# Demodulated linear layer, then capacity-limited top-2 expert feed-forward added to x

A Trainium2 kernel in raw Bass, and a series of changes to it. Each change is traced through the code, then its result is given.

The kernel first runs 16 groups of 512 rows: PE transposes x and multiplies it by the weight, DVE applies the per-batch factors and chooses two experts per token, ACT stores the rows to `hidden`, and the pool scatters token number and gate into `table`. SP copies x to `out` meanwhile and then loads the table into `table_sb`. In the second phase each expert gets a run-time number of 256-slot blocks; the pool gathers a block's rows from `hidden`, PE transposes and multiplies them with float32r high and low parts, ACT applies the gelu, DVE adds the bias and applies the gate, and the pool adds the result into `out` by an accumulating indirect DMA. Every hand-over between engines is a counted semaphore, and `t_done`, `gathered`, `h_open`, `h_ready`, `y_ready` and `y_free` pace the block loops.

## The inputs

The reference program's inputs, by name, type and shape:

~~~text
x: float32 [128, 64, 256]
cond_1024: float32 [128, 256]
L0_cond_weight: float32 [256, 256]
L0_ffn_wr: float32 [8, 256]
L0_ffn_w1: float32 [8, 256, 1024]
L0_ffn_b1: float32 [8, 1024]
L0_ffn_w2: float32 [8, 1024, 256]
L0_ffn_b2: float32 [8, 256]
~~~

## The kernel

This version passes the check below.

~~~python
from contextlib import ExitStack
import numpy as np
import concourse.bass as bass
from concourse import mybir
F32 = mybir.dt.float32
F32R = mybir.dt.float32r
BF16 = mybir.dt.bfloat16
I32 = mybir.dt.int32
ALU = mybir.AluOpType
ACT = mybir.ActivationFunctionType
AX_X = mybir.AxisListType.X
P = 128
B, S, D = 128, 64, 256
E, F, TOP_K = 8, 1024, 2
T = B * S
CAP = max(8, int(max(1, T * TOP_K // E) * 1.25))
KC = D // P
FC = F // P
EPS = 1e-8
TILES = 4
ROWS = TILES * P
GROUPS = T // ROWS
GB = ROWS // S
SUBS = 2
SLOTS = SUBS * P
BLOCKS = CAP // SLOTS
LEAST = 3
TILES_E = CAP // P
COLS = E * TILES_E + SUBS
TABLE = P * COLS
RING = 4
OPEN = 2
assert CAP % SLOTS == 0 and ROWS == 512 and T % (4 * ROWS) == 0
WCOLS = KC * F
PIECE = 512
PIECES = 2 * WCOLS // PIECE
NO_SLOT = float(1 << 22)
BIG = 3.0e38
def build(nc, x, cond, w, wr_t, w1, b1_t, w2, b2, ident, tri, expert_low, slot_base, token_ids,
          plan_consts, empty_table, out):
    hidden = nc.dram_tensor("hidden", [T + P, D], F32, kind="Internal").ap()
    table = nc.dram_tensor("table", [TABLE, 2], I32, kind="Internal").ap()
    x_rows = x.rearrange("b s d -> (b s) d").rearrange("(g j p) d -> g p j d", j=TILES, p=P)
    out_rows = out[0:T, :].rearrange("(g j p) d -> g p j d", j=TILES, p=P)
    hidden_rows = hidden[0:T, :].rearrange("(g j p) d -> g p j d", j=TILES, p=P)
    table_rows = table.rearrange("(p c) v -> p c v", p=P)
    w1_rows = w1.rearrange("e (k p) f -> e p k f", p=P)
    w2_rows = w2.rearrange("e (c p) d -> e p c d", p=P)
    with ExitStack() as ctx:
        def sb(name, shape, dt=F32):
            return ctx.enter_context(nc.sbuf_tensor("sb_" + name, shape, dt))
        def sem(name):
            return ctx.enter_context(nc.semaphore(name))
        bank = [ctx.enter_context(nc.psum_tensor(f"bank{i}", [P, 512], F32)) for i in range(8)]
        ident_sb = sb("ident", [P, P])
        tri_f = sb("tri_f", [P, P])
        tri_sb = sb("tri", [P, P], BF16)
        ones_sb = sb("ones", [P, P], BF16)
        low_sb = sb("expert_low", [P, E])
        base_sb = sb("slot_base", [P, E])
        ids_sb = sb("ids", [P, T // P], I32)
        cond_sb = sb("cond", [P, D])
        w_sb = sb("w", [P, KC, D])
        wsq_sb = sb("wsq", [P, KC, D])
        wr_sb = sb("wr", [P, KC, E])
        b1_sb = sb("b1", [P, E * FC])
        b2_sb = sb("b2", [P, E * D])
        warm_sb = sb("warm", [P, 1])
        b1_now = [sb(f"b1_now{u}", [P, FC]) for u in range(2)]
        zero_sb = sb("zero", [P, D])
        plan_sb = sb("plan_consts", [P, BLOCKS + (E + 1) * E])
        steps_e = sb("steps_e", [P, E, BLOCKS])
        count_e = sb("count_e", [P, E + 1])
        sums_e = sb("sums_e", [P, E + 1, E])
        before_e = sb("before_e", [P, E + 1])
        plan_f = sb("plan_f", [P, E + 1])
        plan = sb("plan", [P, 2 * (E + 1)], I32)
        ys_t = sb("ys_t", [P, KC, B])
        ysq_t = sb("ysq_t", [P, KC, B])
        var_t = sb("var_t", [P, KC * B])
        root_t = sb("root_t", [P, KC * B])
        tmp_t = sb("tmp_t", [P, KC * B])
        d_t = sb("d_t", [P, KC, B])
        x_sb = [sb(f"x{u}", [P, TILES, D]) for u in range(2)]
        xs_t = sb("xs_t", [P, KC, ROWS])
        hid_t = sb("hid_t", [P, KC, ROWS])
        hid_sb = [sb(f"hid{u}", [P, TILES, D]) for u in range(2)]
        RE = [P, TILES, E]
        logits = sb("logits", RE)
        rest = sb("rest", RE)
        hit = sb("hit", RE)
        first = sb("first", RE)
        second = sb("second", RE)
        mask = sb("mask", RE, BF16)
        before = sb("before", [P, TILES + 1, E], BF16)
        slot_e = sb("slot_e", RE)
        over = sb("over", RE)
        top = sb("top", [P, 2, TILES])
        low = sb("low", [P, 2, TILES])
        gap = sb("gap", [P, TILES])
        ratio = sb("ratio", [P, TILES])
        total = sb("total", [P, TILES])
        picked = sb("picked", [P, 2, TILES, E])
        slot_of = sb("slot_of", [P, 2, TILES], I32)
        low_bits = sb("low_bits", [P, 2, TILES], I32)
        high_bits = sb("high_bits", [P, 2, TILES], I32)
        slots = [sb(f"slots{u}", [P, 2, TILES], I32) for u in range(2)]
        pay = [sb(f"pay{u}", [P, 2, TILES, 2], I32) for u in range(2)]
        w_raw = sb("w_raw", [P, 2 * WCOLS])
        w_hi = [sb(f"w_hi{u}", [P, 2 * WCOLS], F32R) for u in range(2)]
        w_lo = [sb(f"w_lo{u}", [P, 2 * WCOLS], F32R) for u in range(2)]
        table_sb = sb("table", [P, COLS, 2], I32)
        gather_ids = sb("gather_ids", [P, SUBS], I32)
        add_ids = sb("add_ids", [P, SUBS], I32)
        ids_ring = sb("ids_ring", [P, 4 * SUBS], I32)
        xg = sb("xg", [P, SUBS, D])
        XT = KC * SLOTS
        xt_hi = sb("xt_hi", [P, XT], F32R)
        xt_lo = sb("xt_lo", [P, XT], F32R)
        h_raw = [sb(f"h_raw{i}", [P, SLOTS]) for i in range(RING)]
        h_hi = [sb(f"h_hi{i}", [P, SLOTS], F32R) for i in range(RING)]
        h_lo = [sb(f"h_lo{i}", [P, SLOTS], F32R) for i in range(RING)]
        y_sb = [sb(f"y{s}", [P, D]) for s in range(SUBS)]
        first_in = sem("first_in")
        const_in = sem("const_in")
        late_in = sem("late_in")
        table_empty = sem("table_empty")
        pad_zero = sem("pad_zero")
        set_dve = sem("set_dve")
        set_pe = sem("set_pe")
        set_act = sem("set_act")
        w_loaded = sem("w_loaded")
        x_loaded = [sem(f"x_loaded{u}") for u in range(2)]
        hid_stored = [sem(f"hid_stored{u}") for u in range(2)]
        scattered = [sem(f"scattered{u}") for u in range(2)]
        out_written = sem("out_written")
        added = sem("added")
        y_free = sem("y_free")
        t_done = sem("t_done")
        xs_ready = sem("xs_ready")
        m_done = sem("m_done")
        hid_ready = sem("hid_ready")
        l_done = sem("l_done")
        back_done = sem("back_done")
        hid_copied = sem("hid_copied")
        step = sem("step")
        chain = sem("chain")
        mask_ready = sem("mask_ready")
        pos_done = sem("pos_done")
        gap_ready = sem("gap_ready")
        ratio_ready = sem("ratio_ready")
        pay_ready = sem("pay_ready")
        pool_paced = sem("pool_paced")
        sp_paced = sem("sp_paced")
        bias_now = sem("bias_now")
        totals_done = sem("totals_done")
        plan_step = sem("plan_step")
        plan_ready = sem("plan_ready")
        table_loaded = sem("table_loaded")
        gather_listed = sem("gather_listed")
        add_listed = sem("add_listed")
        gathered = sem("gathered")
        w_hi_done = sem("w_hi_done")
        w_lo_done = sem("w_lo_done")
        xt_hi_done = sem("xt_hi_done")
        xt_ready = sem("xt_ready")
        xt_used = sem("xt_used")
        h_open = sem("h_open")
        gelu_done = sem("gelu_done")
        h_ready = sem("h_ready")
        y_done = sem("y_done")
        y_biased = sem("y_biased")
        y_ready = sem("y_ready")
        CONSTS = 5
        SPLIT_AT = (2, 3, 4, 5)
        assert PIECES == 2 * len(SPLIT_AT) and LEAST > 2 and BLOCKS < 16
        y_bank = [bank[2], bank[3]]
        h_bank = bank[4:8]
        out_filled = 16 * (1 + GROUPS)
        PEEL = 4
        def plan_of(eng, e):
            both = eng.value_load(plan[0:1, bass.ds(e, 1)], min_val=0)
            before = both // 16
            return before, before + both % 16 + LEAST
        def all_blocks(eng, less=0):
            at = less * (E + 1) + E
            return eng.value_load(plan[0:1, at:at + 1], min_val=16 * (E - less) * LEAST) // 16
        block = ctx.enter_context(nc.Block())
        @block.sync
        def _(sp):
            sp.dma_start(cond_sb[:, :], cond).then_inc(first_in, 16)
            sp.dma_start(ident_sb[:, :], ident).then_inc(first_in, 16)
            sp.dma_start(w_sb[:, :, :], w.rearrange("(k p) o -> p k o", p=P)).then_inc(first_in, 16)
            sp.dma_start(x_sb[1][:, :, :], x_rows[1, :, :, :]).then_inc(x_loaded[1], 16)
            sp.dma_start(table, empty_table).then_inc(table_empty, 16)
            sp.wait_ge(set_dve, 1)
            sp.dma_start(hidden[T:T + P, :], zero_sb[:, :]).then_inc(pad_zero, 16)
            sp.dma_start(out[T:T + P, :], zero_sb[:, :]).then_inc(out_written, 16)
            def load_weights(e):
                sp.dma_start(w_raw[:, 0:WCOLS].rearrange("p (k f) -> p k f", k=KC),
                             w1_rows[e, :, :, :]).then_inc(w_loaded, 16)
                sp.dma_start(w_raw[:, WCOLS:2 * WCOLS].rearrange("p (c d) -> p c d", c=FC),
                             w2_rows[e, :, :, :]).then_inc(w_loaded, 16)
            load_weights(0)
            def stage1(g, u, t, refill=True):
                sp.wait_ge(x_loaded[u], 16 * (t + 1))
                sp.dma_start(out_rows[g, :, :, :], x_sb[u][:, :, :]).then_inc(out_written, 16)
                if refill:
                    sp.wait_ge(out_written, 16 * (g + 2))
                    sp.sem_inc(sp_paced)
                    sp.wait_ge(t_done, g + 1)
                    sp.dma_start(x_sb[u][:, :, :], x_rows[g + 2, :, :, :]).then_inc(x_loaded[u], 16)
            with sp.Fori(0, GROUPS // 2 - 1) as t:
                for u in range(2):
                    stage1(t * 2 + u, u, t)
            for g in range(GROUPS - 2, GROUPS):
                stage1(g, g % 2, g // 2, refill=False)
            for u in range(2):
                sp.wait_ge(scattered[u], 16 * 2 * TILES * (GROUPS // 2))
            sp.dma_start(table_sb[:, :, :], table_rows).then_inc(table_loaded, 16)
            with sp.Fori(0, E) as e:
                sp.wait_ge(w_lo_done, PIECES * (e + 1))
                load_weights((e + 1) % E)
            sp.wait_ge(plan_ready, 1)
            n_all = all_blocks(sp)
            sp.wait_ge(added, n_all * (16 * SUBS))
            sp.sem_inc(sp_paced)
            sp.wait_ge(w_loaded, 32 * (E + 1))
            sp.wait_ge(gathered, n_all * (16 * SUBS) + 16 * SUBS)
            sp.sem_inc(sp_paced)
        @block.gpsimd
        def _(pool):
            pool.wait_ge(table_empty, 16)
            def scatter(g, u, t):
                pool.wait_ge(pay_ready, g + 1)
                pool.sem_inc(pool_paced)
                for j in range(TILES):
                    for c in range(TOP_K):
                        pool.indirect_dma_start(
                            table, bass.IndirectOffsetOnAxis(slots[u][:, c, j:j + 1], axis=0),
                            pay[u][:, c, j, :], None, bounds_check=TABLE - 1, oob_is_err=False,
                        ).then_inc(scattered[u], 16)
            with pool.Fori(0, GROUPS // 2) as t:
                for u in range(2):
                    scatter(t * 2 + u, u, t)
            def gather():
                for s in range(SUBS):
                    pool.indirect_dma_start(
                        xg[:, s, :], None, hidden,
                        bass.IndirectOffsetOnAxis(gather_ids[:, s:s + 1], axis=0),
                    ).then_inc(gathered, 16)
            def list_block(k, tile):
                ids = table_sb[:, bass.ds(tile, SUBS), 0]
                pool.tensor_copy(gather_ids[:, :], ids)
                pool.tensor_copy(ids_ring[:, bass.ds((k % 4) * SUBS, SUBS)], ids).then_inc(gather_listed, 1)
            def add_tile(b, s):
                pool.indirect_dma_start(
                    out, bass.IndirectOffsetOnAxis(add_ids[:, s:s + 1], axis=0),
                    y_sb[s][:, :], None, compute_op=ALU.add,
                ).then_inc(added, 16)
            def add_landed(b, s):
                pool.wait_ge(added, b * (16 * SUBS) + 16 * (s + 1))
                pool.sem_inc(y_free)
            def begin_adds(b):
                pool.wait_ge(y_ready, b * SUBS + 1)
                pool.sem_inc(pool_paced)
                pool.tensor_copy(add_ids[:, :], ids_ring[:, bass.ds((b % 4) * SUBS, SUBS)]).then_inc(add_listed, 1)
                pool.wait_ge(add_listed, b + 1)
                pool.sem_inc(pool_paced)
                add_tile(b, 0)
            def end_adds(b):
                add_landed(b, 0)
                pool.wait_ge(y_ready, b * SUBS + 2)
                pool.sem_inc(pool_paced)
                add_tile(b, 1)
                add_landed(b, 1)
            def one_block(b, tile):
                k = b + 3
                begin_adds(b)
                pool.wait_ge(t_done, GROUPS + k)
                pool.sem_inc(pool_paced)
                list_block(k, tile)
                pool.wait_ge(gather_listed, k + 1)
                pool.sem_inc(pool_paced)
                gather()
                end_adds(b)
            pool.wait_ge(pad_zero, 16)
            for u in range(2):
                pool.wait_ge(hid_stored[u], 16 * (GROUPS // 2))
            pool.sem_inc(y_free, SUBS)
            pool.wait_ge(table_loaded, 16)
            for k in range(3):
                if k > 0:
                    pool.wait_ge(t_done, GROUPS + k)
                list_block(k, k * SUBS)
                pool.wait_ge(gather_listed, k + 1)
                gather()
            pool.wait_ge(out_written, out_filled)
            pool.wait_ge(plan_ready, 1)
            _, end = plan_of(pool, 0)
            with pool.Fori(0, end - 3) as b:
                one_block(b, (b + 3) * SUBS)
            with pool.Fori(1, E) as e:
                both = pool.value_load(plan[0:1, bass.ds(e + (E + 1), 1)], min_val=0)
                start = both // 16
                with pool.Fori(start, start + both % 16 + LEAST) as b:
                    one_block(b, e * TILES_E + (b - start) * SUBS)
            rest = all_blocks(pool, less=1)
            one_block(rest, E * TILES_E)
            for i in (1, 2):
                begin_adds(rest + i)
                end_adds(rest + i)
        @block.tensor
        def _(pe):
            def transpose_x(u, count):
                pe.wait_ge(x_loaded[u], count)
                for k in range(KC):
                    for j in range(TILES):
                        mm = pe.transpose(bank[k][:, j * P:(j + 1) * P], x_sb[u][:, j, k * P:(k + 1) * P],
                                          ident_sb[:, :])
                mm.then_inc(t_done, 1)
            pe.wait_ge(first_in, 16 * 3)
            for k in range(KC):
                last = pe.transpose(bank[7][:, k * P:(k + 1) * P], cond_sb[:, k * P:(k + 1) * P], ident_sb[:, :])
            last.then_inc(set_pe, 1)
            transpose_x(0, 16)
            pe.wait_ge(set_dve, 6)
            for o in range(KC):
                for k in range(KC):
                    last = pe.matmul(bank[6][:, o * B:(o + 1) * B], wsq_sb[:, k, o * P:(o + 1) * P],
                                     ysq_t[:, k, :], start=(k == 0), stop=(k == KC - 1))
            last.then_inc(set_pe, 1)
            def positions(g):
                pe.wait_ge(mask_ready, g + 1)
                pe.matmul(bank[7][:, 0:TILES * E], tri_sb[:, :], mask[:, :, :].rearrange("p j e -> p (j e)"),
                          start=True, stop=False)
                pe.matmul(bank[7][:, 0:TILES * E], ones_sb[:, :],
                          before[:, 0:TILES, :].rearrange("p j e -> p (j e)"),
                          start=False, stop=True).then_inc(pos_done, 1)
            def stage1(g, u, t, more=True):
                pe.wait_ge(xs_ready, KC * (g + 1))
                for o in range(KC):
                    for k in range(KC):
                        mm = pe.matmul(bank[2 + o][:, :], w_sb[:, k, o * P:(o + 1) * P], xs_t[:, k, :],
                                       start=(k == 0), stop=(k == KC - 1))
                    mm.then_inc(m_done, 1)
                if not (isinstance(g, int) and g == 0):
                    positions(g - 1)
                if more:
                    transpose_x(1 - u, 16 * (t + u + 1))
                pe.wait_ge(hid_ready, KC * (g + 1))
                for j in range(TILES):
                    for k in range(KC):
                        mm = pe.matmul(bank[6][:, j * E:(j + 1) * E], hid_t[:, k, j * P:(j + 1) * P],
                                       wr_sb[:, k, :], start=(k == 0), stop=(k == KC - 1))
                mm.then_inc(l_done, 1)
                if not (isinstance(g, int) and g == 0):
                    pe.wait_ge(hid_copied, 2 * g)
                for j in range(TILES):
                    for k in range(KC):
                        mm = pe.transpose(bank[4 + j // 2][:, (j % 2) * D + k * P:(j % 2) * D + (k + 1) * P],
                                          hid_t[:, k, j * P:(j + 1) * P], ident_sb[:, :])
                mm.then_inc(back_done, 1)
            for g in range(2):
                stage1(g, g, 0)
            with pe.Fori(1, GROUPS // 2 - 1) as t:
                for u in range(2):
                    stage1(t * 2 + u, u, t)
            for g in range(GROUPS - 2, GROUPS):
                stage1(g, g % 2, g // 2, more=(g < GROUPS - 1))
            positions(GROUPS - 1)
            pe.matmul(bank[6][:, 0:E], ones_sb[:, :], before[:, TILES, :], start=True, stop=True)\
                .then_inc(totals_done, 1)
            def transpose_block(b):
                pe.wait_ge(gathered, b * (16 * SUBS) + 16 * SUBS)
                for k in range(KC):
                    for s in range(SUBS):
                        mm = pe.transpose(bank[0][:, k * SLOTS + s * P:k * SLOTS + (s + 1) * P],
                                          xg[:, s, k * P:(k + 1) * P], ident_sb[:, :])
                mm.then_inc(t_done, 1)
            def first_product(u, f):
                h = h_bank[f % RING][:, 0:SLOTS]
                for k in range(KC):
                    cols = slice(k * F + f * P, k * F + (f + 1) * P)
                    rows = slice(k * SLOTS, (k + 1) * SLOTS)
                    pe.matmul(h, w_hi[u][:, cols], xt_hi[:, rows], start=(k == 0), stop=False)
                    pe.matmul(h, w_hi[u][:, cols], xt_lo[:, rows], start=False, stop=False)
                    mm = pe.matmul(h, w_lo[u][:, cols], xt_hi[:, rows], start=False, stop=(k == KC - 1))
                if f == FC - 1:
                    mm.then_inc(xt_used, 1)
                if f < RING:
                    mm.then_inc(h_open, 1)
            def second_product(u, f):
                cols = slice(WCOLS + f * D, WCOLS + (f + 1) * D)
                for s in range(SUBS):
                    hi = h_hi[f % RING][:, s * P:(s + 1) * P]
                    lo = h_lo[f % RING][:, s * P:(s + 1) * P]
                    y = y_bank[s][:, 0:D]
                    pe.matmul(y, hi, w_hi[u][:, cols], start=(f == 0), stop=False)
                    pe.matmul(y, hi, w_lo[u][:, cols], start=False, stop=False)
                    mm = pe.matmul(y, lo, w_hi[u][:, cols], start=False, stop=(f == FC - 1))
                    if f == FC - 1:
                        mm.then_inc(y_done, 1)
                if f < FC - RING:
                    mm.then_inc(h_open, 1)
            def one_block(u, u_next, b, weights=None):
                first_product(u, 2)
                first_product(u, 3)
                transpose_block(b + 1)
                pe.wait_ge(h_ready, b * FC + 1)
                first_product(u, 4)
                pe.wait_ge(h_ready, b * FC + 2)
                second_product(u, 0)
                first_product(u, 5)
                second_product(u, 1)
                pe.wait_ge(h_ready, b * FC + 4)
                first_product(u, 6)
                second_product(u, 2)
                first_product(u, 7)
                second_product(u, 3)
                pe.wait_ge(h_ready, b * FC + 6)
                second_product(u, 4)
                second_product(u, 5)
                if weights is not None:
                    pe.wait_ge(w_lo_done, weights)
                pe.wait_ge(xt_ready, b + 2)
                first_product(u_next, 0)
                pe.wait_ge(h_ready, b * FC + 8)
                second_product(u, 6)
                first_product(u_next, 1)
                second_product(u, 7)
            transpose_block(0)
            pe.wait_ge(w_lo_done, PIECES)
            pe.wait_ge(xt_ready, 1)
            for f in range(OPEN):
                first_product(0, f)
            pe.wait_ge(plan_ready, 1)
            with pe.Fori(0, E // 2) as pair:
                for u in range(2):
                    start, end = plan_of(pe, pair * 2 + u)
                    with pe.Fori(start, end - 1) as b:
                        one_block(u, u, b)
                    one_block(u, 1 - u, end - 1, PIECES * (pair * 2 + u + 2))
        @block.scalar
        def _(act):
            act.dma_start(x_sb[0][:, :, :], x_rows[0, :, :, :]).then_inc(x_loaded[0], 16)
            act.dma_start(wr_sb[:, :, :], wr_t.rearrange("(k p) e -> p k e", p=P)).then_inc(const_in, 16)
            for tile, src in ((low_sb, expert_low), (tri_f, tri), (base_sb, slot_base), (ids_sb, token_ids)):
                act.dma_start(tile[:, :], src).then_inc(const_in, 16)
            act.wait_ge(set_dve, 7)
            act.activation(root_t[:, :], var_t[:, :], ACT.Sqrt).then_inc(set_act, 1)
            def split_piece(u, i, n_loaded):
                if i == 0:
                    act.wait_ge(w_loaded, n_loaded)
                cols = slice(i * PIECE, (i + 1) * PIECE)
                act.copy(w_hi[u][:, cols], w_raw[:, cols]).then_inc(w_hi_done, 1)
            def stage1(g, u, t):
                act.wait_ge(back_done, g + 1)
                if not (isinstance(t, int) and t == 0):
                    act.wait_ge(hid_stored[u], 16 * t)
                for h in range(2):
                    act.copy(hid_sb[u][:, 2 * h:2 * h + 2, :].rearrange("p j d -> p (j d)"),
                             bank[4 + h][:, :]).then_inc(hid_copied, 1)
                act.wait_ge(hid_copied, 2 * (g + 1))
                act.dma_start(hidden_rows[g, :, :, :], hid_sb[u][:, :, :]).then_inc(hid_stored[u], 16)
                act.wait_ge(gap_ready, g + 1)
                act.activation(ratio[:, :], gap[:, :], ACT.Exp).then_inc(ratio_ready, 1)
            for g in range(2):
                stage1(g, g, 0)
            with act.Fori(1, GROUPS // 2) as t:
                for u in range(2):
                    stage1(t * 2 + u, u, t)
            def split_rows():
                act.copy(xt_hi[:, :], bank[0][:, :]).then_inc(xt_hi_done, 1)
            for i in range(PIECES):
                split_piece(0, i, 32)
            for tile, src in ((plan_sb, plan_consts), (b1_sb, b1_t),
                              (b2_sb, b2.rearrange("e d -> (e d)").partition_broadcast(P))):
                act.dma_start(tile[:, :], src).then_inc(late_in, 16)
            act.wait_ge(late_in, 16 * 3)
            act.activation(warm_sb[:, :], zero_sb[:, 0:1], ACT.Gelu_apprx_tanh)
            act.wait_ge(t_done, GROUPS + 1)
            split_rows()
            act.wait_ge(plan_ready, 1)
            def gelu(u, b, f):
                act.wait_ge(h_open, b * FC + (f + 1))
                for h in (h_raw, h_hi):
                    ins = act.activation(h[f % RING][:, :], h_bank[f % RING][:, 0:SLOTS], ACT.Gelu_apprx_tanh,
                                         bias=b1_now[u][:, f:f + 1])
                ins.then_inc(gelu_done, 1)
            def one_block(u, e, b, piece0):
                for f in range(FC):
                    gelu(u, b, f)
                    if f == 6:
                        act.wait_ge(xt_used, b + 1)
                        split_rows()
                    if piece0 is not None and f in SPLIT_AT:
                        split_piece(1 - u, piece0 + SPLIT_AT.index(f), 32 * (e + 2))
            with act.Fori(0, E // 2) as pair:
                for u in range(2):
                    e = pair * 2 + u
                    act.copy(b1_now[u][:, :], b1_sb[:, bass.ds(e * FC, FC)]).then_inc(bias_now, 1)
                    act.wait_ge(bias_now, e + 1)
                    start, end = plan_of(act, e)
                    for j in range(2):
                        one_block(u, e, start + j, j * len(SPLIT_AT))
                    with act.Fori(start + 2, end) as b:
                        one_block(u, e, b, None)
            n_all = all_blocks(act)
            for f in range(2):
                gelu(0, n_all, f)
        @block.vector
        def _(dve):
            def by_batch(tile, k, g):
                return tile[:, k, bass.ds(g * GB, GB)].unsqueeze(2).to_broadcast([P, GB, S])
            def scale_x(g):
                dve.wait_ge(t_done, g + 1)
                for k in range(KC):
                    dve.tensor_tensor(xs_t[:, k, :].rearrange("p (b s) -> p b s", s=S),
                                      bank[k][:, :].rearrange("p (b s) -> p b s", s=S),
                                      by_batch(ys_t, k, g), ALU.mult).then_inc(xs_ready, 1)
            dve.memset(zero_sb[:, :], 0.0).then_inc(set_dve, 1)
            dve.memset(ones_sb[:, :], 1.0)
            dve.memset(before[:, :, :], 0.0)
            dve.wait_ge(first_in, 16 * 3)
            scale = 1.0 / float(np.sqrt(np.float32(D)))
            dve.tensor_tensor(wsq_sb[:, :, :], w_sb[:, :, :], w_sb[:, :, :], ALU.mult).then_inc(set_dve, 1)
            dve.wait_ge(set_pe, 1)
            ys_flat = ys_t[:, :, :].rearrange("p k b -> p (k b)")
            ysq_flat = ysq_t[:, :, :].rearrange("p k b -> p (k b)")
            d_flat = d_t[:, :, :].rearrange("p k b -> p (k b)")
            dve.tensor_scalar(ys_flat, bank[7][:, 0:KC * B], scale, None, ALU.mult).then_inc(set_dve, 1)
            dve.wait_ge(set_dve, 3)
            dve.tensor_tensor(ysq_flat, ys_flat, ys_flat, ALU.mult).then_inc(set_dve, 3)
            scale_x(0)
            dve.wait_ge(set_pe, 2)
            dve.tensor_scalar(var_t[:, :], bank[6][:, 0:KC * B], EPS, None, ALU.add).then_inc(set_dve, 1)
            dve.wait_ge(set_act, 1)
            dve.reciprocal(root_t[:, :], root_t[:, :]).then_inc(set_dve, 1)
            dve.wait_ge(set_dve, 8)
            dve.tensor_tensor(tmp_t[:, :], root_t[:, :], root_t[:, :], ALU.mult).then_inc(set_dve, 1)
            dve.wait_ge(set_dve, 9)
            dve.tensor_tensor(tmp_t[:, :], tmp_t[:, :], var_t[:, :], ALU.mult).then_inc(set_dve, 1)
            dve.wait_ge(set_dve, 10)
            dve.tensor_scalar(tmp_t[:, :], tmp_t[:, :], -0.5, 1.5, ALU.mult, ALU.add).then_inc(set_dve, 1)
            dve.wait_ge(set_dve, 11)
            dve.tensor_tensor(d_flat, tmp_t[:, :], root_t[:, :], ALU.mult).then_inc(set_dve, 1)
            dve.wait_ge(set_dve, 12)
            def split_piece(u, i, count):
                cols = slice(i * PIECE, (i + 1) * PIECE)
                dve.wait_ge(w_hi_done, count)
                dve.tensor_tensor(w_lo[u][:, cols], w_raw[:, cols], w_hi[u][:, cols].bitcast(F32),
                                  ALU.subtract).then_inc(w_lo_done, 1)
            dve.wait_ge(const_in, 16 * CONSTS)
            dve.tensor_copy(tri_sb[:, :], tri_f[:, :]).then_inc(set_dve, 1)
            STEPS = 20
            low3 = low_sb[:, :].unsqueeze(1).to_broadcast(RE)
            base3 = base_sb[:, :].unsqueeze(1).to_broadcast(RE)
            def over_e(a):
                return a.unsqueeze(2).to_broadcast(RE)
            def scale_hidden(g):
                for o in range(KC):
                    dve.wait_ge(m_done, KC * g + (o + 1))
                    dve.tensor_tensor(hid_t[:, o, :].rearrange("p (b s) -> p b s", s=S),
                                      bank[2 + o][:, :].rearrange("p (b s) -> p b s", s=S),
                                      by_batch(d_t, o, g), ALU.mult).then_inc(hid_ready, 1)
            def route(g, u, t, choose=True, list_last=True):
                count = [0]
                def mark(ins):
                    count[0] += 1
                    ins.then_inc(step, 1)
                    return count[0]
                def after(n):
                    dve.wait_ge(step, g * STEPS + n)
                def begin_list():
                    dve.wait_ge(pos_done, g)
                    pos = bank[7][:, 0:TILES * E].rearrange("p (j e) -> p j e", e=E)
                    dve.tensor_scalar(over[:, :, :], pos, float(CAP), NO_SLOT, ALU.is_gt, ALU.mult)
                    n = mark(dve.tensor_tensor(slot_e[:, :, :], pos, base3, ALU.add))
                    dve.tensor_copy(before[:, 0, :], before[:, TILES, :])
                    dve.wait_ge(ratio_ready, g)
                    m = mark(dve.tensor_scalar(total[:, :], ratio[:, :], 1.0, None, ALU.add))
                    after(n)
                    n = mark(dve.tensor_tensor(slot_e[:, :, :], slot_e[:, :, :], over[:, :, :], ALU.add))
                    after(m)
                    m = mark(dve.reciprocal(total[:, :], total[:, :]))
                    if not (isinstance(t, int) and t == 0):
                        dve.wait_ge(scattered[u], (16 * TOP_K * TILES) * t)
                    for c in range(TOP_K):
                        dve.tensor_copy(pay[u][:, c, :, 0], ids_sb[:, bass.ds((g - 1) * TILES, TILES)])
                    after(n)
                    dve.tensor_tensor(picked[:, 0, :, :], first[:, :, :], slot_e[:, :, :], ALU.mult)
                    n = mark(dve.tensor_tensor(picked[:, 1, :, :], second[:, :, :], slot_e[:, :, :], ALU.mult))
                    return n, m
                def whole(make, *args):
                    with nc.allow_low_precision(reason="whole numbers below 2**24"):
                        return make(*args)
                if list_last:
                    n, m = begin_list()
                if choose:
                    dve.wait_ge(l_done, g + 1)
                    one = mark(dve.tensor_copy(logits[:, :, :].rearrange("p j e -> p (j e)"), bank[6][:, 0:TILES * E]))
                if list_last:
                    after(m)
                    gates = pay[u].bitcast(F32)
                    dve.tensor_copy(gates[:, 0, :, 1], total[:, :])
                    dve.tensor_tensor(gates[:, 1, :, 1], total[:, :], ratio[:, :], ALU.mult)
                if choose:
                    after(one)
                    one = mark(dve.tensor_reduce(top[:, 0, :], logits[:, :, :], AX_X, ALU.max))
                if list_last:
                    after(n)
                    n = mark(whole(dve.tensor_reduce, slot_of[:, :, :], picked[:, :, :, :], AX_X, ALU.add))
                if choose:
                    after(one)
                    one = mark(dve.tensor_tensor(hit[:, :, :], logits[:, :, :], over_e(top[:, 0, :]), ALU.is_equal))
                if list_last:
                    after(n)
                    dve.tensor_scalar(low_bits[:, :, :], slot_of[:, :, :], P - 1, None, ALU.bitwise_and)
                    n = mark(dve.tensor_scalar(high_bits[:, :, :], slot_of[:, :, :], P.bit_length() - 1, None,
                                               ALU.arith_shift_right))
                if choose:
                    after(one)
                    one = mark(dve.tensor_tensor(hit[:, :, :], hit[:, :, :], low3, ALU.mult))
                if list_last:
                    after(n)
                    whole(dve.scalar_tensor_tensor, slots[u][:, :, :], low_bits[:, :, :], float(COLS),
                          high_bits[:, :, :], ALU.mult, ALU.add).then_inc(pay_ready, 1)
                if not choose:
                    return
                after(one)
                one = mark(dve.tensor_reduce(low[:, 0, :], hit[:, :, :], AX_X, ALU.min))
                after(one)
                one = mark(dve.tensor_tensor(first[:, :, :], low3, over_e(low[:, 0, :]), ALU.is_equal))
                after(one)
                one = mark(dve.scalar_tensor_tensor(rest[:, :, :], first[:, :, :], -BIG, logits[:, :, :],
                                                    ALU.mult, ALU.add))
                after(one)
                one = mark(dve.tensor_reduce(top[:, 1, :], rest[:, :, :], AX_X, ALU.max))
                after(one)
                one = mark(dve.tensor_tensor(hit[:, :, :], rest[:, :, :], over_e(top[:, 1, :]), ALU.is_equal))
                dve.tensor_tensor(gap[:, :], top[:, 1, :], top[:, 0, :], ALU.subtract).then_inc(gap_ready, 1)
                after(one)
                one = mark(dve.tensor_tensor(hit[:, :, :], hit[:, :, :], low3, ALU.mult))
                after(one)
                one = mark(dve.tensor_reduce(low[:, 1, :], hit[:, :, :], AX_X, ALU.min))
                after(one)
                one = mark(dve.tensor_tensor(second[:, :, :], low3, over_e(low[:, 1, :]), ALU.is_equal))
                after(one)
                one = mark(dve.tensor_tensor(mask[:, :, :], first[:, :, :], second[:, :, :], ALU.add))
                after(one)
                for j in range(TILES):
                    ins = dve.tensor_tensor(before[:, j + 1, :], before[:, j, :], mask[:, j, :], ALU.add)
                    if j < TILES - 1:
                        ins.then_inc(chain, 1)
                        dve.wait_ge(chain, g * (TILES - 1) + (j + 1))
                if STEPS > count[0]:
                    dve.sem_inc(step, STEPS - count[0])
                ins.then_inc(mask_ready, 1)
            def stage1(g, u, t, more=True):
                scale_hidden(g)
                if more:
                    scale_x(g + 1)
                route(g, 1 - u, t - 1 + u, list_last=not (isinstance(g, int) and g == 0))
            for g in range(PEEL):
                stage1(g, g % 2, g // 2)
            with dve.Fori(PEEL // 2, GROUPS // 2 - 1) as t:
                for u in range(2):
                    stage1(t * 2 + u, u, t)
            for g in range(GROUPS - 2, GROUPS):
                stage1(g, g % 2, g // 2, more=(g < GROUPS - 1))
            route(GROUPS, (GROUPS - 1) % 2, (GROUPS - 1) // 2, choose=False)
            dve.wait_ge(late_in, 16 * 3)
            dve.wait_ge(totals_done, 1)
            dve.tensor_tensor(steps_e[:, :, :], bank[6][:, 0:E].unsqueeze(2).to_broadcast([P, E, BLOCKS]),
                              plan_sb[:, 0:BLOCKS].unsqueeze(1).to_broadcast([P, E, BLOCKS]),
                              ALU.is_gt).then_inc(plan_step, 1)
            dve.wait_ge(plan_step, 1)
            dve.tensor_reduce(count_e[:, 0:E], steps_e[:, :, :], AX_X, ALU.add)
            dve.memset(count_e[:, E:E + 1], 0.0).then_inc(plan_step, 1)
            dve.wait_ge(plan_step, 2)
            dve.tensor_scalar(count_e[:, 0:E], count_e[:, 0:E], float(LEAST), None, ALU.max).then_inc(plan_step, 1)
            dve.wait_ge(plan_step, 3)
            dve.tensor_tensor(sums_e[:, :, :], count_e[:, 0:E].unsqueeze(1).to_broadcast([P, E + 1, E]),
                              plan_sb[:, BLOCKS:].rearrange("p (a e) -> p a e", e=E),
                              ALU.mult).then_inc(plan_step, 1)
            dve.wait_ge(plan_step, 4)
            dve.tensor_reduce(before_e[:, :], sums_e[:, :, :], AX_X, ALU.add).then_inc(plan_step, 1)
            dve.tensor_scalar(count_e[:, 0:E], count_e[:, 0:E], -float(LEAST), None, ALU.add).then_inc(plan_step, 1)
            dve.wait_ge(plan_step, 6)
            with nc.allow_low_precision(reason="whole numbers below 2**24"):
                dve.scalar_tensor_tensor(plan[:, 0:E + 1], before_e[:, :], 16.0, count_e[:, :], ALU.mult, ALU.add)
                dve.scalar_tensor_tensor(plan_f[:, :], before_e[:, :], 16.0, count_e[:, :],
                                         ALU.mult, ALU.add).then_inc(plan_step, 1)
                dve.wait_ge(plan_step, 7)
                dve.tensor_scalar(plan[:, E + 1:], plan_f[:, :], -16.0 * LEAST, None, ALU.add).then_inc(plan_ready, 1)
            def split_rows(b):
                dve.wait_ge(xt_hi_done, b + 1)
                dve.tensor_tensor(xt_lo[:, :], bank[0][:, :], xt_hi[:, :].bitcast(F32), ALU.subtract).then_inc(xt_ready, 1)
            def split_chunk(b, f):
                dve.wait_ge(gelu_done, b * FC + (f + 1))
                dve.tensor_tensor(h_lo[f % RING][:, :], h_raw[f % RING][:, :],
                                  h_hi[f % RING][:, :].bitcast(F32), ALU.subtract).then_inc(h_ready, 1)
            for i in range(PIECES):
                split_piece(0, i, i + 1)
            split_rows(0)
            dve.wait_ge(plan_ready, 1)
            for f in range(2):
                split_chunk(0, f)
            def one_block(u, e, b, tile, piece0):
                for f in range(2, FC):
                    split_chunk(b, f)
                    if f == 6:
                        split_rows(b + 1)
                    if piece0 is not None and f in SPLIT_AT:
                        i = piece0 + SPLIT_AT.index(f)
                        split_piece(1 - u, i, PIECES * (e + 1) + (i + 1))
                split_chunk(b + 1, 0)
                for s in range(SUBS):
                    dve.wait_ge(y_free, b * SUBS + (s + 1))
                    dve.wait_ge(y_done, b * SUBS + (s + 1))
                    dve.tensor_tensor(y_sb[s][:, :], y_bank[s][:, 0:D], b2_sb[:, bass.ds(e * D, D)],
                                      ALU.add).then_inc(y_biased, 1)
                split_chunk(b + 1, 1)
                for s in range(SUBS):
                    dve.wait_ge(y_biased, b * SUBS + (s + 1))
                    dve.tensor_scalar(y_sb[s][:, :], y_sb[s][:, :],
                                      table_sb.bitcast(F32)[:, bass.ds(tile + s, 1), 1],
                                      None, ALU.mult).then_inc(y_ready, 1)
            with dve.Fori(0, E // 2) as pair:
                for u in range(2):
                    e = pair * 2 + u
                    start, end = plan_of(dve, e)
                    for j in range(2):
                        one_block(u, e, start + j, e * TILES_E + j * SUBS, j * len(SPLIT_AT))
                    with dve.Fori(start + 2, end) as b:
                        one_block(u, e, b, e * TILES_E + (b - start) * SUBS, None)
def constants():
    p = np.arange(P)
    empty = np.zeros((TABLE, 2), np.int32)
    empty[:, 0] = T + np.arange(TABLE) // COLS
    more_than = np.arange(BLOCKS) * SLOTS
    earlier = np.arange(E)[None, :] < np.arange(E + 1)[:, None]
    return {
        "ident": np.eye(P, dtype=np.float32),
        "tri": (p[:, None] <= p[None, :]).astype(np.float32),
        "expert_low": np.tile(np.arange(E, dtype=np.float32) - E, (P, 1)),
        "slot_base": np.tile(np.arange(E, dtype=np.float32) * CAP - 1, (P, 1)),
        "token_ids": (np.arange(T // P, dtype=np.int32)[None, :] * P + p[:, None].astype(np.int32)),
        "plan_consts": np.tile(np.concatenate([more_than, earlier.ravel()]).astype(np.float32), (P, 1)),
        "empty_table": empty,
    }
def kernel(x, cond_1024, L0_cond_weight, L0_ffn_wr, L0_ffn_w1, L0_ffn_b1, L0_ffn_w2, L0_ffn_b2):
    import concourse.bacc as bacc
    from concourse.bass_utils import run_bass_kernel_spmd
    arrays = {
        "x": x,
        "cond": cond_1024,
        "w": L0_cond_weight,
        "wr_t": np.asarray(L0_ffn_wr).T,
        "w1": L0_ffn_w1,
        "b1_t": np.asarray(L0_ffn_b1).reshape(E, FC, P).transpose(2, 0, 1).reshape(P, E * FC),
        "w2": L0_ffn_w2,
        "b2": L0_ffn_b2,
        **constants(),
    }
    arrays = {f"in_{k}": np.ascontiguousarray(v) for k, v in arrays.items()}
    nc = bacc.Bacc("TRN2", target_bir_lowering=False, num_devices=1)
    args = [nc.dram_tensor(k, v.shape, mybir.dt.from_np(v.dtype), kind="ExternalInput").ap()
            for k, v in arrays.items()]
    out = nc.dram_tensor("out_rows", (T + P, D), F32, kind="ExternalOutput").ap()
    build(nc, *args, out)
    r = run_bass_kernel_spmd(nc, [arrays], core_ids=[0])
    return r.results[0]["out_rows"][:T].reshape(B, S, D)
~~~

## The check

Each version is built for the chip and then run in the instruction-level simulator with its race detector on. The run must end, and the outputs must be finite and agree with the reference within bounds. A version can fail by a data race (a PSUM bank conflict among them), a semaphore race, a deadlock, NaN or inf, wrong values, a read of memory that it has not written, or a refusal by the build. The simulator fills memory that was never written with NaN and refuses most reads of bytes that still belong to an earlier tile.

## Change 1, to the kernel above

~~~diff
--- before.py
+++ after.py
@@ -34,11 +34,12 @@
 WCOLS = KC * F
 PIECE = 512
 PIECES = 2 * WCOLS // PIECE
+PAD = SUBS * P
 NO_SLOT = float(1 << 22)
 BIG = 3.0e38
 def build(nc, x, cond, w, wr_t, w1, b1_t, w2, b2, ident, tri, expert_low, slot_base, token_ids,
           plan_consts, empty_table, out):
-    hidden = nc.dram_tensor("hidden", [T + P, D], F32, kind="Internal").ap()
+    hidden = nc.dram_tensor("hidden", [T + PAD, D], F32, kind="Internal").ap()
     table = nc.dram_tensor("table", [TABLE, 2], I32, kind="Internal").ap()
     x_rows = x.rearrange("b s d -> (b s) d").rearrange("(g j p) d -> g p j d", j=TILES, p=P)
     out_rows = out[0:T, :].rearrange("(g j p) d -> g p j d", j=TILES, p=P)
@@ -113,6 +114,7 @@
         gather_ids = sb("gather_ids", [P, SUBS], I32)
         add_ids = sb("add_ids", [P, SUBS], I32)
         ids_ring = sb("ids_ring", [P, 4 * SUBS], I32)
+        xg_first = sb("xg_first", [P, SUBS, D])
         xg = sb("xg", [P, SUBS, D])
         XT = KC * SLOTS
         xt_hi = sb("xt_hi", [P, XT], F32R)
@@ -176,7 +178,7 @@
         assert PIECES == 2 * len(SPLIT_AT) and LEAST > 2 and BLOCKS < 16
         y_bank = [bank[2], bank[3]]
         h_bank = bank[4:8]
-        out_filled = 16 * (1 + GROUPS)
+        out_filled = 16 * (SUBS + GROUPS)
         PEEL = 4
         def plan_of(eng, e):
             both = eng.value_load(plan[0:1, bass.ds(e, 1)], min_val=0)
@@ -194,8 +196,10 @@
             sp.dma_start(x_sb[1][:, :, :], x_rows[1, :, :, :]).then_inc(x_loaded[1], 16)
             sp.dma_start(table, empty_table).then_inc(table_empty, 16)
             sp.wait_ge(set_dve, 1)
-            sp.dma_start(hidden[T:T + P, :], zero_sb[:, :]).then_inc(pad_zero, 16)
-            sp.dma_start(out[T:T + P, :], zero_sb[:, :]).then_inc(out_written, 16)
+            for s in range(SUBS):
+                rows = slice(T + s * P, T + (s + 1) * P)
+                sp.dma_start(hidden[rows, :], zero_sb[:, :]).then_inc(pad_zero, 16)
+                sp.dma_start(out[rows, :], zero_sb[:, :]).then_inc(out_written, 16)
             def load_weights(e):
                 sp.dma_start(w_raw[:, 0:WCOLS].rearrange("p (k f) -> p k f", k=KC),
                              w1_rows[e, :, :, :]).then_inc(w_loaded, 16)
@@ -206,7 +210,7 @@
                 sp.wait_ge(x_loaded[u], 16 * (t + 1))
                 sp.dma_start(out_rows[g, :, :, :], x_sb[u][:, :, :]).then_inc(out_written, 16)
                 if refill:
-                    sp.wait_ge(out_written, 16 * (g + 2))
+                    sp.wait_ge(out_written, 16 * (g + 1 + SUBS))
                     sp.sem_inc(sp_paced)
                     sp.wait_ge(t_done, g + 1)
                     sp.dma_start(x_sb[u][:, :, :], x_rows[g + 2, :, :, :]).then_inc(x_loaded[u], 16)
@@ -243,10 +247,10 @@
             with pool.Fori(0, GROUPS // 2) as t:
                 for u in range(2):
                     scatter(t * 2 + u, u, t)
-            def gather():
+            def gather(into=xg):
                 for s in range(SUBS):
                     pool.indirect_dma_start(
-                        xg[:, s, :], None, hidden,
+                        into[:, s, :], None, hidden,
                         bass.IndirectOffsetOnAxis(gather_ids[:, s:s + 1], axis=0),
                     ).then_inc(gathered, 16)
             def list_block(k, tile):
@@ -258,9 +262,9 @@
                     out, bass.IndirectOffsetOnAxis(add_ids[:, s:s + 1], axis=0),
                     y_sb[s][:, :], None, compute_op=ALU.add,
                 ).then_inc(added, 16)
-            def add_landed(b, s):
-                pool.wait_ge(added, b * (16 * SUBS) + 16 * (s + 1))
-                pool.sem_inc(y_free)
+            def adds_landed(b):
+                pool.wait_ge(added, b * (16 * SUBS) + 16 * SUBS)
+                pool.sem_inc(y_free, SUBS)
             def begin_adds(b):
                 pool.wait_ge(y_ready, b * SUBS + 1)
                 pool.sem_inc(pool_paced)
@@ -269,11 +273,10 @@
                 pool.sem_inc(pool_paced)
                 add_tile(b, 0)
             def end_adds(b):
-                add_landed(b, 0)
                 pool.wait_ge(y_ready, b * SUBS + 2)
                 pool.sem_inc(pool_paced)
                 add_tile(b, 1)
-                add_landed(b, 1)
+                adds_landed(b)
             def one_block(b, tile):
                 k = b + 3
                 begin_adds(b)
@@ -294,7 +297,7 @@
                     pool.wait_ge(t_done, GROUPS + k)
                 list_block(k, k * SUBS)
                 pool.wait_ge(gather_listed, k + 1)
-                gather()
+                gather(xg if k else xg_first)
             pool.wait_ge(out_written, out_filled)
             pool.wait_ge(plan_ready, 1)
             _, end = plan_of(pool, 0)
@@ -371,12 +374,12 @@
             positions(GROUPS - 1)
             pe.matmul(bank[6][:, 0:E], ones_sb[:, :], before[:, TILES, :], start=True, stop=True)\
                 .then_inc(totals_done, 1)
-            def transpose_block(b):
+            def transpose_block(b, rows=xg):
                 pe.wait_ge(gathered, b * (16 * SUBS) + 16 * SUBS)
                 for k in range(KC):
                     for s in range(SUBS):
                         mm = pe.transpose(bank[0][:, k * SLOTS + s * P:k * SLOTS + (s + 1) * P],
-                                          xg[:, s, k * P:(k + 1) * P], ident_sb[:, :])
+                                          rows[:, s, k * P:(k + 1) * P], ident_sb[:, :])
                 mm.then_inc(t_done, 1)
             def first_product(u, f):
                 h = h_bank[f % RING][:, 0:SLOTS]
@@ -429,7 +432,7 @@
                 second_product(u, 6)
                 first_product(u_next, 1)
                 second_product(u, 7)
-            transpose_block(0)
+            transpose_block(0, xg_first)
             pe.wait_ge(w_lo_done, PIECES)
             pe.wait_ge(xt_ready, 1)
             for f in range(OPEN):
@@ -738,7 +741,7 @@
 def constants():
     p = np.arange(P)
     empty = np.zeros((TABLE, 2), np.int32)
-    empty[:, 0] = T + np.arange(TABLE) // COLS
+    empty[:, 0] = T + np.arange(TABLE) // COLS + P * (np.arange(TABLE) % COLS % SUBS)
     more_than = np.arange(BLOCKS) * SLOTS
     earlier = np.arange(E)[None, :] < np.arange(E + 1)[:, None]
     return {
@@ -768,7 +771,7 @@
     nc = bacc.Bacc("TRN2", target_bir_lowering=False, num_devices=1)
     args = [nc.dram_tensor(k, v.shape, mybir.dt.from_np(v.dtype), kind="ExternalInput").ap()
             for k, v in arrays.items()]
-    out = nc.dram_tensor("out_rows", (T + P, D), F32, kind="ExternalOutput").ap()
+    out = nc.dram_tensor("out_rows", (T + PAD, D), F32, kind="ExternalOutput").ap()
     build(nc, *args, out)
     r = run_bass_kernel_spmd(nc, [arrays], core_ids=[0])
     return r.results[0]["out_rows"][:T].reshape(B, S, D)
~~~

The change doubles the padding rows of hidden and out, gathers block 0 into a separate xg_first, and issues a block's second add without waiting for the first to land. Two things are to be checked: whether the gathers wait until every padding row of hidden has been zeroed under pad_zero, and whether the two adds in flight together always name different rows of out.

Each `hidden[rows, :]` write adds 16 to `pad_zero`, 32 in all, while `pool.wait_ge(pad_zero, 16)` asks for half. SP issues both `hidden` writes before the second `out[rows, :]` write, each of 128 rows and so over 16 engines. The Trainium skill's page "DMA: Bandwidth & Descriptors" states that an engine's semaphore increment lands after all that engine's earlier writes. In `stage1` with g = 0 SP waits for `out_written` of 48, both pad writes plus group 0, so all the padding is zero there. The `table_sb` load follows on SP, and every gather follows `pool.wait_ge(table_loaded, 16)`.

The two adds use table columns c and c + 1, and c is even for every block. Empty entries name T + p + 128 · (c % 2): rows T to T+127 for tile 0, T+128 to T+255 for tile 1. Filled entries of one expert are different tokens, since `rest` rules out the first choice. `adds_landed(b)` awaits both before the next block's adds.

Block 0 uses `xg_first` in both its gather and `transpose_block(0, xg_first)`.

Verdict: it passes the check.

Result: the version passed the check.

## Change 2, on top of change 1

~~~diff
--- before.py
+++ after.py
@@ -161,6 +161,7 @@
         table_loaded = sem("table_loaded")
         gather_listed = sem("gather_listed")
         add_listed = sem("add_listed")
+        gathered_first = sem("gathered_first")
         gathered = sem("gathered")
         w_hi_done = sem("w_hi_done")
         w_lo_done = sem("w_lo_done")
@@ -230,7 +231,7 @@
             sp.wait_ge(added, n_all * (16 * SUBS))
             sp.sem_inc(sp_paced)
             sp.wait_ge(w_loaded, 32 * (E + 1))
-            sp.wait_ge(gathered, n_all * (16 * SUBS) + 16 * SUBS)
+            sp.wait_ge(gathered, n_all * (16 * SUBS))
             sp.sem_inc(sp_paced)
         @block.gpsimd
         def _(pool):
@@ -247,12 +248,12 @@
             with pool.Fori(0, GROUPS // 2) as t:
                 for u in range(2):
                     scatter(t * 2 + u, u, t)
-            def gather(into=xg):
+            def gather(into=xg, block_ids=gather_ids, landed=gathered):
                 for s in range(SUBS):
                     pool.indirect_dma_start(
                         into[:, s, :], None, hidden,
-                        bass.IndirectOffsetOnAxis(gather_ids[:, s:s + 1], axis=0),
-                    ).then_inc(gathered, 16)
+                        bass.IndirectOffsetOnAxis(block_ids[:, s:s + 1], axis=0),
+                    ).then_inc(landed, 16)
             def list_block(k, tile):
                 ids = table_sb[:, bass.ds(tile, SUBS), 0]
                 pool.tensor_copy(gather_ids[:, :], ids)
@@ -287,17 +288,20 @@
                 pool.sem_inc(pool_paced)
                 gather()
                 end_adds(b)
-            pool.wait_ge(pad_zero, 16)
+            pool.wait_ge(pad_zero, 16 * SUBS)
             for u in range(2):
                 pool.wait_ge(hid_stored[u], 16 * (GROUPS // 2))
             pool.sem_inc(y_free, SUBS)
             pool.wait_ge(table_loaded, 16)
-            for k in range(3):
-                if k > 0:
+            pool.tensor_copy(ids_ring[:, 0:SUBS], table_sb[:, 0:SUBS, 0]).then_inc(gather_listed, 1)
+            pool.wait_ge(gather_listed, 1)
+            gather(xg_first, ids_ring, gathered_first)
+            for k in range(1, 3):
+                if k == 2:
                     pool.wait_ge(t_done, GROUPS + k)
                 list_block(k, k * SUBS)
                 pool.wait_ge(gather_listed, k + 1)
-                gather(xg if k else xg_first)
+                gather()
             pool.wait_ge(out_written, out_filled)
             pool.wait_ge(plan_ready, 1)
             _, end = plan_of(pool, 0)
@@ -374,8 +378,7 @@
             positions(GROUPS - 1)
             pe.matmul(bank[6][:, 0:E], ones_sb[:, :], before[:, TILES, :], start=True, stop=True)\
                 .then_inc(totals_done, 1)
-            def transpose_block(b, rows=xg):
-                pe.wait_ge(gathered, b * (16 * SUBS) + 16 * SUBS)
+            def transpose_block(rows=xg):
                 for k in range(KC):
                     for s in range(SUBS):
                         mm = pe.transpose(bank[0][:, k * SLOTS + s * P:k * SLOTS + (s + 1) * P],
@@ -409,7 +412,8 @@
             def one_block(u, u_next, b, weights=None):
                 first_product(u, 2)
                 first_product(u, 3)
-                transpose_block(b + 1)
+                pe.wait_ge(gathered, b * (16 * SUBS) + 16 * SUBS)
+                transpose_block()
                 pe.wait_ge(h_ready, b * FC + 1)
                 first_product(u, 4)
                 pe.wait_ge(h_ready, b * FC + 2)
@@ -432,7 +436,8 @@
                 second_product(u, 6)
                 first_product(u_next, 1)
                 second_product(u, 7)
-            transpose_block(0, xg_first)
+            pe.wait_ge(gathered_first, 16 * SUBS)
+            transpose_block(xg_first)
             pe.wait_ge(w_lo_done, PIECES)
             pe.wait_ge(xt_ready, 1)
             for f in range(OPEN):
~~~

The change reads block 0's gather offsets from ids_ring, counts those gathers on gathered_first, lists block 1 without waiting for block 0, and raises the pad_zero wait. Two things are to be checked: whether every wait on gathered matches a count that starts at block 1, and whether ids_ring and gather_ids keep their entries until the gathers that read them have landed.

Block 0's two gathers add 32 to `gathered_first`, and PE waits for 32 there before `transpose_block(xg_first)`. On `gathered` each block from 1 on adds 32, so blocks 1 to k make 32k. In `one_block` PE waits for 32b + 32 and transposes block b + 1, which is that count. SP's last wait, `n_all * (16 * SUBS)`, covers blocks 1 to n_all, the last being the spare one. Block 2 is listed after `t_done` reaches 18, that is 16 groups, block 0 and block 1, and each later block k after 16 + k, so no later gather fills an earlier count.

Block 0's gathers read `ids_ring[:, 0:2]`. Listing block 1 writes `gather_ids`, unused so far, and ring columns 2:4, and its rows go to `xg`. Columns 0:2 are rewritten for k = 4, behind `t_done` of 20 and behind `begin_adds(0)`, whose copy was awaited on `add_listed`. `gather_ids` changes for block 2 only after PE saw 32 on `gathered`.

`gather_listed` counts 1, 2, 3 as awaited, and two padding writes of 16 meet the `pad_zero` wait of 32.

Verdict: it passes the check.

Result: the version passed the check.

## Change 3, on top of change 1

~~~diff
--- before.py
+++ after.py
@@ -287,13 +287,15 @@
                 pool.sem_inc(pool_paced)
                 gather()
                 end_adds(b)
-            pool.wait_ge(pad_zero, 16)
+            pool.wait_ge(pad_zero, 16 * SUBS)
             for u in range(2):
                 pool.wait_ge(hid_stored[u], 16 * (GROUPS // 2))
             pool.sem_inc(y_free, SUBS)
             pool.wait_ge(table_loaded, 16)
             for k in range(3):
-                if k > 0:
+                if k == 1:
+                    pool.wait_ge(gathered, 16 * SUBS)
+                if k == 2:
                     pool.wait_ge(t_done, GROUPS + k)
                 list_block(k, k * SUBS)
                 pool.wait_ge(gather_listed, k + 1)
~~~

The change raises the pad_zero wait to cover both padding writes and lets block 1 be listed once block 0's gathers have landed, instead of after its transposes. Two things are to be checked: whether gather_ids is rewritten only after block 0's gathers have finished with it, and whether transpose_block's waits on gathered still identify the right block when block 1's gathers start earlier.

Block 0's two gathers read `gather_ids[:, 0:1]` and `gather_ids[:, 1:2]`, and each adds 16 to `gathered`. Nothing else has been issued on that semaphore when the pool reaches `pool.wait_ge(gathered, 16 * SUBS)`, so 32 is the full count of both. The Trainium skill's page "DMA: Bandwidth & Descriptors" says that the full increment means the data has landed. Only then does `list_block(1, SUBS)` rewrite `gather_ids`; in `ids_ring` it writes columns 2:4, beside block 0's 0:2.

PE waits for 32 before block 0 and for 64 before block 1. Block 1's increments begin after the pool saw 32, so 32 means block 0 alone. Block 2 is listed behind `t_done` of 18, made of 16 groups plus blocks 0 and 1, so PE has passed 64 by then. Block 1 lands in `xg` while PE may still read block 0 from `xg_first`, so the early start overwrites nothing.

The two padding writes add 16 each to `pad_zero`, which meets its wait of 32.

Verdict: it passes the check.

Result: the version passed the check.
